# A change to a kernel

A Trainium2 kernel in Tile. Each change is traced through the code before it is run; then its result is given, and at the end why.

## The inputs

From the reference program:

~~~python
kernel_name = 'mk_macaron_d1_jaxref_r4_72aa84'
_drawn_inputs = setup_inputs
def setup_inputs(seed: int=0):
    np.random.seed(seed)
    _w = jnp.asarray
    def _L0_attn_setup():
        import jax, jax.numpy as jnp
        import numpy as np
        B, S, D = (2, 512, 512)
        N_HEADS, N_KV_HEADS = (16, 4)
        HEAD_DIM = D // N_HEADS
        def _apply_rope(xh, positions):
            Dh = xh.shape[-1]
            half = Dh // 2
            freqs = 1.0 / 10000.0 ** (jnp.arange(half, dtype=jnp.float32) / half)
            angles = positions[:, None].astype(jnp.float32) * freqs[None, :]
            cos, sin = (jnp.cos(angles), jnp.sin(angles))
            xp = xh.reshape(*xh.shape[:-1], half, 2)
            x0, x1 = (xp[..., 0], xp[..., 1])
            r0 = x0 * cos - x1 * sin
            r1 = x0 * sin + x1 * cos
            return jnp.stack([r0, r1], axis=-1).reshape(xh.shape)
        key = jax.random.key(seed)
        ks = jax.random.split(key, 5)
        x = jax.random.normal(ks[0], (B, S, D), dtype=jnp.float32)
        W_q = jax.random.normal(ks[1], (D, D), dtype=jnp.float32) * 0.02
        W_k = jax.random.normal(ks[2], (D, N_KV_HEADS * HEAD_DIM), dtype=jnp.float32) * 0.02
        W_v = jax.random.normal(ks[3], (D, N_KV_HEADS * HEAD_DIM), dtype=jnp.float32) * 0.02
        W_o = jax.random.normal(ks[4], (D, D), dtype=jnp.float32) * 0.02
        return {'x': x, 'W_q': W_q, 'W_k': W_k, 'W_v': W_v, 'W_o': W_o}
    _L0_attn_in = _L0_attn_setup()
    def _L0_ffn_setup():
        import jax, jax.numpy as jnp
        import numpy as np
        def _sparsify_2to4(h):
            B, S, I = h.shape
            g = h.reshape(B, S, I // 4, 4)
            a = jnp.abs(g)
            _, idx = jax.lax.top_k(a, 2)
            pos = jnp.arange(4)
            mask = (pos == idx[..., 0:1]) | (pos == idx[..., 1:2])
            return (g * mask.astype(g.dtype)).reshape(B, S, I)
        key = jax.random.key(seed)
        k1, k2, k3, k4 = jax.random.split(key, 4)
        B, S, H, I = (4, 512, 512, 2048)
        x = jax.random.normal(k1, (B, S, H), dtype=jnp.float32)
        w_gate = jax.random.normal(k2, (H, I), dtype=jnp.float32) / np.sqrt(H)
        w_up = jax.random.normal(k3, (H, I), dtype=jnp.float32) / np.sqrt(H)
        w_down = jax.random.normal(k4, (I, H), dtype=jnp.float32) / np.sqrt(I)
        return {'x': x, 'w_gate': w_gate, 'w_up': w_up, 'w_down': w_down}
    _L0_ffn_in = _L0_ffn_setup()
    _d = {'L0_attn_x': _L0_attn_in['x'], 'L0_attn_W_q': _L0_attn_in['W_q'], 'L0_attn_W_k': _L0_attn_in['W_k'], 'L0_attn_W_v': _L0_attn_in['W_v'], 'L0_attn_W_o': _L0_attn_in['W_o'], 'L0_ffn_w_gate': _L0_ffn_in['w_gate'], 'L0_ffn_w_up': _L0_ffn_in['w_up'], 'L0_ffn_w_down': _L0_ffn_in['w_down']}
    _x0 = _d['L0_attn_x']
    _d['L0_attn_x'] = jax.random.normal(jax.random.fold_in(jax.random.key(seed), 1), (8, 512, 512), dtype=_x0.dtype)
    del _x0
    return _d
def setup_inputs(seed=0):
    import zlib
    import numpy as np
    out = dict(_drawn_inputs(seed))
    spreads = {}
    factors = {'L0_attn_W_q': 8.0, 'L0_attn_W_k': 8.0, 'L0_attn_W_v': 5.002, 'L0_attn_W_o': 5.093}
    for name, (base, spread) in spreads.items():
        noise = np.random.default_rng([zlib.crc32(name.encode()), seed]).standard_normal(out[name].shape)
        drawn = base * np.exp(spread * noise) if base else spread * noise
        out[name] = jnp.asarray(drawn.astype(out[name].dtype))
    for name, factor in factors.items():
        out[name] = (out[name] * factor).astype(out[name].dtype)
    return out
~~~

## The kernel

This version passes the check below.

~~~python
import math
from contextlib import ExitStack
from functools import partial
import concourse.bass as bass
import concourse.tile as tile
from concourse import mybir
from concourse._compat import with_exitstack
from concourse.masks import make_identity
FP = mybir.dt.float32
BF = mybir.dt.bfloat16
AF = mybir.ActivationFunctionType
ALU = mybir.AluOpType
AX = mybir.AxisListType
PSUM = bass.MemoryType.PSUM
P = 128
N_HEADS, N_KV, HD = 16, 4, 32
EPS = 1e-5
SWAP = [i ^ 1 for i in range(32)]
@with_exitstack
def macaron_block(
    ctx: ExitStack,
    tc: tile.TileContext,
    x: bass.AP,
    w_gate: bass.AP,
    w_up: bass.AP,
    w_down: bass.AP,
    w_q: bass.AP,
    w_k: bass.AP,
    w_v: bass.AP,
    w_o: bass.AP,
    rope: bass.AP,
    out: bass.AP,
):
    nc = tc.nc
    B, S, D = x.shape
    ND = D // P
    NT = S // P
    NCH = w_gate.shape[0]
    KV = N_KV * HD
    HALF = S // 2
    const = ctx.enter_context(tc.tile_pool(name="const", bufs=1))
    dram = ctx.enter_context(tc.tile_pool(name="dram", bufs=1, space=bass.MemoryType.DRAM))
    xp = ctx.enter_context(tc.tile_pool(name="xp", bufs=1))
    xtp = ctx.enter_context(tc.tile_pool(name="xtp", bufs=2))
    hp = ctx.enter_context(tc.tile_pool(name="hp", bufs=3))
    ep = ctx.enter_context(tc.tile_pool(name="ep", bufs=2))
    wdp = ctx.enter_context(tc.tile_pool(name="wdp", bufs=3))
    sp = ctx.enter_context(tc.tile_pool(name="sp", bufs=1))
    wap = ctx.enter_context(tc.tile_pool(name="wap", bufs=1))
    qkvp = ctx.enter_context(tc.tile_pool(name="qkvp", bufs=1))
    pp = ctx.enter_context(tc.tile_pool(name="pp", bufs=2))
    work = ctx.enter_context(tc.tile_pool(name="work", bufs=4))
    small = ctx.enter_context(tc.tile_pool(name="small", bufs=3))
    ps_mm = ctx.enter_context(tc.tile_pool(name="ps_mm", bufs=3, space=PSUM))
    ps_sc = ctx.enter_context(tc.tile_pool(name="ps_sc", bufs=1, space=PSUM))
    ps_acc = ctx.enter_context(tc.tile_pool(name="ps_acc", bufs=1, space=PSUM))
    ident = const.tile([P, P], FP, name="ident")
    make_identity(nc, ident)
    identb = const.tile([P, P], BF, name="identb")
    nc.vector.tensor_copy(identb, ident)
    ones = const.tile([P, P], BF, name="ones")
    nc.vector.memset(ones, 1.0)
    ones32 = const.tile([P, HD], FP, name="ones32")
    nc.vector.memset(ones32, 1.0)
    minus_half = const.tile([P, 1], FP, name="minus_half")
    nc.vector.memset(minus_half, -0.5)
    tokens = []
    for b in range(B):
        between = [dram.tile([S, D], FP, name=f"x{i}_{b}") for i in (1, 2)]
        tokens.append([x[b], *between, out[b]])
    def load_x(b, i):
        xb = xp.tile([P, NT, D], FP, tag="x", name="x")
        for t in range(NT):
            nc.sync.dma_start(out=xb[:, t, :], in_=tokens[b][i][t * P : (t + 1) * P, :])
        return xb
    xs = {(0, 0): load_x(0, 0)}
    wg, wu = [], []
    for c in range(NCH):
        g = [const.tile([P, ND, P], FP, name=f"wg_{c}_{r}") for r in range(4)]
        u = [const.tile([P, ND, P], FP, name=f"wu_{c}_{r}") for r in range(4)]
        for r in range(4):
            nc.sync.dma_start(out=g[r], in_=w_gate[c, r])
            nc.sync.dma_start(out=u[r], in_=w_up[c, r])
        wg.append(g)
        wu.append(u)
    pieces = []
    for i in range(2):
        z = const.tile([P, NT, N_KV, HD], BF, name=f"z_{i}")
        nc.vector.memset(z, 0.0)
        pieces.append(z)
    n_copies = [0]
    def evacuate(dst, src):
        n_copies[0] += 1
        if n_copies[0] % 2:
            nc.scalar.copy(dst, src)
        else:
            nc.vector.tensor_copy(dst, src)
    def transposed(parts):
        kind = parts[0].dtype
        tr = ps_mm.tile([P, 4, P], kind, tag="mm", name="tr")
        for c, part in enumerate(parts):
            nc.tensor.transpose(tr[:, c, :], part, ident if kind == FP else identb)
        return tr
    def layernorm_t(xb, got, src=None):
        got["xT"] = xT = xtp.tile([P, ND, S], FP, tag="xT", name="xT")
        for t in range(NT):
            xn = work.tile([P, D], FP, tag="w", name="xn")
            if xb is None:
                nc.sync.dma_start(out=xn, in_=src[t * P : (t + 1) * P, :])
                xt = xn
            else:
                xt = xb[:, t, :]
            st = small.tile([P, 6], FP, tag="st", name="st")
            nc.vector.bn_stats(out=st, in_=xt)
            mv = small.tile([P, 2], FP, tag="mv", name="mv")
            nc.vector.bn_aggr(out=mv, in_=st)
            rs = small.tile([P, 3], FP, tag="rs", name="rs")
            va, r0, q = rs[:, 0:1], rs[:, 1:2], rs[:, 2:3]
            nc.gpsimd.tensor_scalar(va, mv[:, 1:2], EPS, None, ALU.add)
            nc.gpsimd.tensor_tensor(r0, va, minus_half, ALU.pow)
            for _ in range(2):
                nc.gpsimd.tensor_tensor(q, r0, r0, ALU.mult)
                nc.gpsimd.tensor_tensor(q, q, va, ALU.mult)
                nc.gpsimd.tensor_scalar(q, q, -0.5, 1.5, ALU.mult, ALU.add)
                nc.gpsimd.tensor_tensor(r0, r0, q, ALU.mult)
            nc.vector.tensor_scalar(xn, xt, mv[:, 0:1], r0, ALU.subtract, ALU.mult)
            yield 1
            tr = transposed([xn[:, c * P : (c + 1) * P] for c in range(ND)])
            evacuate(xT[:, :, t * P : (t + 1) * P], tr)
            yield 1
    def keep_two_of_four(h, sums=None, halves=(0, 1)):
        for half in halves:
            cols = slice(half * HALF, (half + 1) * HALF)
            hh = h[:, :, cols]
            a = sp.tile([P, 4, HALF], FP, tag="a", name="a")
            nc.scalar.activation(a, hh, AF.Abs)
            m = sp.tile([P, 8, HALF], BF, tag="m", name="m")
            g01, g23, g02, g13, g03, g12, s0, s1 = (m[:, i, :] for i in range(8))
            nc.vector.tensor_tensor(m[:, 0:2, :], a[:, 0:4:2, :], a[:, 1:4:2, :], ALU.is_ge)
            nc.vector.tensor_tensor(m[:, 2:4, :], a[:, 0:2, :], a[:, 2:4, :], ALU.is_ge)
            nc.vector.tensor_tensor(g03, a[:, 0, :], a[:, 3, :], ALU.is_ge)
            nc.vector.tensor_tensor(g12, a[:, 1, :], a[:, 2, :], ALU.is_ge)
            yield
            nc.vector.tensor_tensor(s0, g01, g02, ALU.add)
            nc.vector.tensor_tensor(s0, s0, g03, ALU.add)
            nc.vector.tensor_tensor(s1, g12, g13, ALU.add)
            nc.vector.tensor_tensor(s1, s1, g01, ALU.subtract)
            nc.vector.tensor_tensor(g02, g02, g12, ALU.add)
            nc.vector.tensor_tensor(g02, g23, g02, ALU.subtract)
            nc.vector.tensor_tensor(g03, g03, g13, ALU.add)
            nc.vector.tensor_tensor(g03, g03, g23, ALU.add)
            yield
            for r, (s, op, n) in enumerate(
                ((s0, ALU.is_ge, 2.0), (s1, ALU.is_ge, 1.0), (g02, ALU.is_ge, 0.0), (g03, ALU.is_le, 1.0))
            ):
                nc.vector.scalar_tensor_tensor(hh[:, r, :], s, n, hh[:, r, :], op, ALU.mult)
            if sums is not None:
                (h11, h21), (h12, h22) = ([h[:, i::2, :HALF], h[:, i::2, HALF:]] for i in range(2))
                if half == 0:
                    nc.gpsimd.tensor_tensor(sums[:, 2], h11, h12, ALU.add)
                else:
                    nc.gpsimd.tensor_tensor(sums[:, 1], h21, h22, ALU.add)
                    nc.gpsimd.tensor_tensor(sums[:, 0], h11, h22, ALU.add)
                    nc.gpsimd.tensor_tensor(h12, h12, h22, ALU.subtract)
                    nc.gpsimd.tensor_tensor(h21, h21, h11, ALU.subtract)
            yield
    sparsity = [iter(())]
    owed = []
    HD2 = D // 2
    PRODUCTS = (
        ("11", "12-22", ((0, 1, 1), (1, 1, 1))),
        ("11+12", "22", ((0, 0, -1), (0, 1, 1))),
        ("22", "21-11", ((0, 0, 1), (1, 0, 1))),
        ("21+22", "11", ((1, 0, 1), (1, 1, -1))),
        ("11+22", "11+22", ((0, 0, 1), (1, 1, 1))),
        ("12-22", "21+22", ((0, 0, 1),)),
        ("21-11", "11+12", ((1, 1, 1),)),
    )
    combined = {
        (g, name): dram.tile([P, 4, HD2], FP, name=f"wd_{g}_{i}")
        for g in range(NCH // 2)
        for i, name in enumerate(("11+22", "12-22", "21-11", "11+12", "21+22"))
    }
    def combine_down():
        for c in range(NCH):
            raw = pp.tile([P, 4, D], FP, tag="p", name="raw")
            nc.sync.dma_start(out=raw, in_=w_down[c])
            quarter = {f"{i + 1}{j + 1}": raw[:, i::2, j * HD2 : (j + 1) * HD2] for i in range(2) for j in range(2)}
            sums = wap.tile([P, 6, 2, HD2], FP, tag="wa", name="sums")
            for i, name in enumerate(("11+22", "12-22", "21-11", "11+12", "21+22")):
                op = ALU.add if name[2] == "+" else ALU.subtract
                nc.vector.tensor_tensor(sums[:, i], quarter[name[:2]], quarter[name[3:]], op)
                nc.sync.dma_start(out=combined[c // 2, name][:, c % 2 * 2 : c % 2 * 2 + 2, :], in_=sums[:, i])
            yield 1
    def down_weights(g, name):
        w = wdp.tile([P, 4, HD2], FP, tag="wd", name="wd")
        if (g, name) in combined:
            nc.sync.dma_start(out=w, in_=combined[g, name])
        else:
            i = int(name[0]) - 1
            for q in range(2):
                nc.sync.dma_start(
                    out=w[:, 2 * q : 2 * q + 2, :], in_=w_down[2 * g + q][:, i::2, i * HD2 : (i + 1) * HD2]
                )
        return w
    def ffn(b, final, last):
        xT = normed[b, final]["xT"]
        done = tokens[b][3 if final else 1]
        def store(xb, ts):
            for t in ts:
                nc.sync.dma_start(out=done[t * P : (t + 1) * P, :], in_=xb[:, t, :])
        def products(hs, g):
            operands = []
            def load():
                if len(operands) < len(PRODUCTS):
                    operands.append(down_weights(g, PRODUCTS[len(operands)][1]))
            def product(i):
                name, _, quarters = PRODUCTS[i]
                y = ps_mm.tile([P, 2, HD2], FP, tag="mm", name="y")
                for t in range(2):
                    for n in range(4):
                        h, e = hs[n // 2]
                        if name in ("11+22", "21+22", "11+12"):
                            part = e[:, ("11+22", "21+22", "11+12").index(name), n % 2, :]
                        else:
                            row, col = int(name[0]) - 1, int(name[1]) - 1
                            part = h[:, 2 * (n % 2) + col, row * HALF : (row + 1) * HALF]
                        nc.tensor.matmul(
                            out=y[:, t, :],
                            lhsT=part[:, t * P : (t + 1) * P],
                            rhs=operands[i][:, n, :],
                            start=(n == 0),
                            stop=(n == 3),
                        )
                load()
                xb = xs[b, final]
                for half, side, sign in quarters:
                    to = xb[:, 2 * half : 2 * half + 2, side * HD2 : (side + 1) * HD2]
                    nc.vector.scalar_tensor_tensor(to, y, 0.5 * sign, to, ALU.mult, ALU.add)
                if g == NCH // 2 - 1 and i >= 5:
                    store(xb, (0, 1) if i == 5 else (2, 3))
            for _ in range(3):
                load()
            return [partial(product, i) for i in range(len(PRODUCTS))]
        def down(h, w, c, t):
            xb = xs[b, final]
            y = ps_mm.tile([P, D], FP, tag="mm", name="y")
            for r in range(4):
                nc.tensor.matmul(
                    out=y, lhsT=h[:, r, t * P : (t + 1) * P], rhs=w[:, r, :], start=(r == 0), stop=(r == 3)
                )
            nc.vector.scalar_tensor_tensor(xb[:, t, :], y, 0.5, xb[:, t, :], ALU.mult, ALU.add)
            if c == NCH - 1:
                store(xb, (t,))
        def hidden(h, c, r, cols):
            n = cols.stop - cols.start
            gate = ps_mm.tile([P, n], FP, tag="mm", name="gate")
            up = ps_mm.tile([P, n], FP, tag="mm", name="up")
            for ps, w in ((gate, wg[c][r]), (up, wu[c][r])):
                for k in range(ND):
                    nc.tensor.matmul(
                        out=ps, lhsT=w[:, k, :], rhs=xT[:, k, cols], start=(k == 0), stop=(k == ND - 1)
                    )
                if ps is gate:
                    nc.scalar.activation(h[:, r, cols], gate, AF.Silu)
                else:
                    nc.vector.tensor_tensor(h[:, r, cols], h[:, r, cols], up, ALU.mult)
                yield n / S
        hs = []
        for c in range(NCH):
            plain = last and c >= NCH - 2
            parts = 2 if last and c == NCH - 1 else 1
            h = hp.tile([P, 4, S], FP, tag="h", name="h")
            if plain:
                w = pp.tile([P, 4, D], FP, tag="p", name="wd_plain")
                nc.sync.dma_start(out=w, in_=w_down[c])
                e = None
            else:
                e = ep.tile([P, 3, 2, HALF], FP, tag="e", name="e")
            for part in range(parts):
                cols = slice(part * S // parts, (part + 1) * S // parts)
                for r in range(4):
                    for groups in hidden(h, c, r, cols):
                        yield groups
                        next(sparsity[0], None)
                    if c % 2 == 0:
                        n = 0 if r == 0 else 2
                    elif part == 0 and r == 0:
                        n = 1
                    else:
                        n = 2 if part == parts - 1 and r in (1, 2) else 0
                    for y in owed[:n]:
                        y()
                        yield 1
                    del owed[:n]
                    if c == 1 and r == 1 and (b, final) not in xs:
                        xs[b, final] = load_x(b, 2 if final else 0)
                for _ in sparsity[0]:
                    pass
                sparsity[0] = keep_two_of_four(h, e, range(part * 2 // parts, (part + 1) * 2 // parts))
                next(sparsity[0])
            hs.append((h, e))
            if plain:
                owed.extend(partial(down, h, w, c, t) for t in range(NT))
            elif c % 2:
                owed.extend(products(hs[-2:], c // 2))
    def rotated(dst, ps, scale, cs):
        sw = work.tile([P, S], FP, tag="w", name="sw")
        nc.vector.stream_shuffle(sw, ps, SWAP)
        nc.vector.scalar_tensor_tensor(dst, ps, scale, cs[:, 0, :], ALU.mult, ALU.mult)
        nc.vector.scalar_tensor_tensor(sw, sw, scale, cs[:, 1, :], ALU.mult, ALU.mult)
        nc.vector.tensor_tensor(dst, dst, sw, ALU.add)
    def attention(b):
        wa = wap.tile([P, ND, D + 2 * KV], FP, tag="wa", name="wqkv")
        for src, at in ((w_k, D), (w_q, 0), (w_v, D + KV)):
            nc.sync.dma_start(
                out=wa[:, :, at : at + src.shape[1]], in_=src.rearrange("(c p) n -> p c n", p=P)
            )
        cs = pp.tile([P, 4, S], FP, tag="p", name="cs")
        nc.sync.dma_start(out=cs[:, :2, :], in_=rope.rearrange("a p s -> p a s"))
        got = {}
        yield from layernorm_t(None, got, tokens[b][1])
        xT = got["xT"]
        qT = qkvp.tile([P, ND, S], FP, tag="qT", name="qT")
        kT = qkvp.tile([P, S], FP, tag="kT", name="kT")
        v = qkvp.tile([P, NT, KV], FP, tag="v", name="v")
        def projected(dst, at, scale):
            ps = ps_mm.tile([P, S], FP, tag="mm", name="proj")
            for k in range(ND):
                nc.tensor.matmul(
                    out=ps, lhsT=wa[:, k, at : at + P], rhs=xT[:, k, :], start=(k == 0), stop=(k == ND - 1)
                )
            rotated(dst, ps, scale, cs)
        projected(kT, D, 1.0)
        yield 2
        for c in range(ND):
            projected(qT[:, c, :], c * P, 1.0 / math.sqrt(HD))
            yield 2
        vps = ps_mm.tile([P, NT, KV], FP, tag="mm", name="vps")
        for t in range(NT):
            for k in range(ND):
                nc.tensor.matmul(
                    out=vps[:, t, :],
                    lhsT=xT[:, k, t * P : (t + 1) * P],
                    rhs=wa[:, k, D + KV : D + 2 * KV],
                    start=(k == 0),
                    stop=(k == ND - 1),
                )
        nc.scalar.copy(v, vps)
        yield 2
        heads = [slice(kv * HD, (kv + 1) * HD) for kv in range(N_KV)]
        def scores(c, t, nm):
            sc = ps_sc.tile([P, N_KV, S], FP, tag="sc", name="sc")
            for kv, rows in enumerate(heads):
                nc.tensor.matmul(
                    out=sc[:, kv, :], lhsT=qT[rows, c, t * P : (t + 1) * P], rhs=kT[rows, :], start=True, stop=True
                )
            nc.vector.tensor_reduce(nm[:, t, :], sc, AX.X, ALU.max, negate=True)
        def in_pieces(c, nm):
            z = pieces[c % 2]
            nc.vector.tensor_copy(z[:, :, :, 0], nm)
            for i in (1, 2):
                nc.vector.tensor_tensor(nm, nm, z[:, :, :, i - 1], ALU.subtract)
                nc.vector.tensor_copy(z[:, :, :, i], nm)
        def pieces_by_row(c):
            tr = transposed([pieces[c % 2][:, t, :, :].rearrange("p h d -> p (h d)") for t in range(NT)])
            mT = small.tile([P, S], BF, tag="mT", name="mT", bufs=2)
            evacuate(mT, tr.rearrange("p t q -> p (t q)"))
            return mT
        def exponentials(c, t, mT):
            st = ps_sc.tile([P, N_KV, S], FP, tag="sc", name="st")
            for kv, rows in enumerate(heads):
                nc.tensor.matmul(
                    out=st[:, kv, :], lhsT=kT[rows, t * P : (t + 1) * P], rhs=qT[rows, c, :], start=True, stop=False
                )
            for kv in range(N_KV):
                rows = slice(kv * HD, kv * HD + 3)
                nc.tensor.matmul(out=st[:, kv, :], lhsT=ones[rows, :], rhs=mT[rows, :], start=False, stop=True)
            p = pp.tile([P, N_KV, S], FP, tag="p", name="p")
            nc.scalar.activation(p, st, AF.Exp)
            return p
        def weighted(t, ops, p, before):
            for kv, rows in enumerate(heads):
                nc.tensor.matmul(
                    out=ops[rows, :], lhsT=v[:, t, rows], rhs=p[:, kv, :], start=(t == 0), stop=(t == NT - 1)
                )
            if before is not None:
                nc.gpsimd.tensor_tensor(p, p, before, ALU.add)
        def divided(c, ops, p):
            den = ps_mm.tile([P, S], FP, tag="mm", name="den")
            for kv, rows in enumerate(heads):
                nc.tensor.matmul(out=den[rows, :], lhsT=ones32, rhs=p[:, kv, :], start=True, stop=True)
            rT = work.tile([P, S], FP, tag="w", name="rT")
            nc.vector.reciprocal(rT, den)
            nc.vector.tensor_tensor(qT[:, c, :], ops, rT, ALU.mult)
        def maxima():
            return small.tile([P, NT, N_KV], FP, tag="nm", name="nm")
        nm = maxima()
        for t in range(NT):
            scores(0, t, nm)
            yield 4
        in_pieces(0, nm)
        yield 4
        mT = pieces_by_row(0)
        last = None
        for c in range(ND):
            ops = None
            nm = maxima()
            p = before = None
            for t in range(NT):
                if t == 1 and last is not None:
                    divided(*last)
                    last = None
                if t:
                    if t == 1:
                        ops = ps_acc.tile([P, S], FP, tag="acc", name="ops")
                    weighted(t - 1, ops, p, before)
                if c + 1 < ND:
                    scores(c + 1, t, nm)
                yield 4
                before, p = p, exponentials(c, t, mT)
                yield 4
            weighted(NT - 1, ops, p, before)
            if c + 1 < ND:
                in_pieces(c + 1, nm)
                yield 4
                mT = pieces_by_row(c + 1)
            else:
                yield 4
            last = (c, ops, p)
        yield 4
        divided(*last)
        wo = wap.tile([P, ND, D + 2 * KV], FP, tag="wa", name="wo")
        nc.sync.dma_start(out=wo[:, :, :D], in_=w_o.rearrange("(c p) n -> p c n", p=P))
        for t in range(NT):
            xt = work.tile([P, D], FP, tag="w", name="xt")
            nc.sync.dma_start(out=xt, in_=tokens[b][1][t * P : (t + 1) * P, :])
            y = ps_mm.tile([P, D], FP, tag="mm", name="y")
            for k in range(ND):
                nc.tensor.matmul(
                    out=y, lhsT=qT[:, k, t * P : (t + 1) * P], rhs=wo[:, k, :D], start=(k == 0), stop=(k == ND - 1)
                )
            nc.vector.tensor_tensor(xt, y, xt, ALU.add)
            nc.sync.dma_start(out=tokens[b][2][t * P : (t + 1) * P, :], in_=xt)
            yield 2
    normed = {(b, i): {} for b in range(B) for i in range(2)}
    blocks = [(0, 0), (1, 0)]
    for b in range(2, B):
        blocks += [(b, 0), (b - 2, 1)]
    blocks += [(B - 2, 1), (B - 1, 1)]
    WIDTH = 8 * NCH + 7 * NCH // 2
    ATTENTION = 2 * NT + 2 * (ND + 2) + 4 * NT + 4 + ND * (8 * NT + 4) + 4 + 2 * NT
    def normalised(b, i):
        return layernorm_t(None, normed[b, i], tokens[b][2 * i])
    def place(b, i):
        return WIDTH * blocks.index((b, i))
    sides = []
    for b, i in blocks[1:]:
        sides.append((place(b, i) - 11, place(b, i) - 2, 2 * NT, partial(normalised, b, i)))
    at = 0
    for b in range(B):
        left = place(B - 1, 1) - 12 - at
        first = max(at, place(b, 0) + WIDTH + 19)
        if first % WIDTH > 26:
            first += WIDTH - first % WIDTH
        last = min(place(b, 1) - 12, max(at + left / (B - b), first + 1.4 * WIDTH))
        sides.append((first, last, ATTENTION, partial(attention, b)))
        at = last
    sides.append((8, 30, NCH, combine_down))
    sides.sort(key=lambda s: s[0])
    for _ in layernorm_t(xs[0, 0], normed[0, 0]):
        pass
    n, running = 7.0, []
    for b, i in blocks:
        for groups in ffn(b, i, (b, i) == blocks[-1]):
            n += groups
            while sides and sides[0][0] <= n:
                first, last, weight, stage = sides.pop(0)
                running.append([first, last, weight, stage(), 0.0])
            for side in list(running):
                first, last, weight, stage, done = side
                due = weight * min(1.0, (n - first) / (last - first))
                while side[4] < due:
                    step = next(stage, None)
                    if step is None:
                        running.remove(side)
                        break
                    side[4] += step
    for i, y in enumerate(owed):
        for _ in sparsity[0] if i == 2 else ():
            pass
        y()
def _rope_tables(seq):
    import numpy as np
    half = HD // 2
    freqs = np.float32(1.0) / np.float32(10000.0) ** (np.arange(half, dtype=np.float32) / np.float32(half))
    angles = np.arange(seq, dtype=np.float32)[None, :] * np.repeat(freqs, 2)[:, None]
    sign = np.where(np.arange(HD) % 2 == 0, np.float32(-1), np.float32(1))[:, None]
    tables = np.stack([np.cos(angles), sign * np.sin(angles)])
    return np.ascontiguousarray(np.tile(tables, (1, P // HD, 1)).astype(np.float32))
def kernel(**inputs):
    import numpy as np
    import concourse.bacc as bacc
    from concourse.bass_utils import run_bass_kernel_spmd
    def given(name):
        return np.asarray(inputs[name])
    x = given("L0_attn_x")
    B, S, D = x.shape
    def by_groups(w):
        ff = w.shape[1]
        w = w.reshape(D // P, P, ff // (4 * P), P, 4)
        return w.transpose(2, 4, 1, 0, 3)
    w_down = given("L0_ffn_w_down")
    laid_out = {
        "x": x,
        "w_gate": by_groups(given("L0_ffn_w_gate")),
        "w_up": by_groups(given("L0_ffn_w_up")),
        "w_down": w_down.reshape(w_down.shape[0] // (4 * P), P, 4, D),
        "w_q": given("L0_attn_W_q"),
        "w_k": given("L0_attn_W_k"),
        "w_v": given("L0_attn_W_v"),
        "w_o": given("L0_attn_W_o"),
        "rope": _rope_tables(S),
    }
    nc = bacc.Bacc("TRN2", target_bir_lowering=False, num_devices=1)
    arrays, args = {}, []
    for name, a in laid_out.items():
        a = np.ascontiguousarray(a)
        arrays[f"in_{name}"] = a
        args.append(nc.dram_tensor(f"in_{name}", a.shape, mybir.dt.from_np(a.dtype), kind="ExternalInput").ap())
    args.append(nc.dram_tensor("out_0", (B, S, D), FP, kind="ExternalOutput").ap())
    with tile.TileContext(nc) as tc:
        macaron_block(tc, *args)
    r = run_bass_kernel_spmd(nc, [arrays], core_ids=[0])
    return r.results[0]["out_0"]
~~~

## The check

Each version is built for the chip and then run in the instruction-level simulator with its race detector on. The run must end, and the outputs must be finite and agree with the reference within bounds. A version can fail by a data race, a semaphore race, a deadlock, NaN or inf, wrong values, a read of memory that it has not written, or a refusal by the build. The simulator fills memory that was never written with NaN and refuses most reads of bytes that still belong to an earlier tile. Tile gives a tile its slot at its first write; tiles of one tag take their slots in the order in which the code first writes them, while other ready work may be reordered; a deadlock over slots is found when the kernel is built.

## Change 1, to the kernel above

~~~diff
--- before.py
+++ after.py
@@ -49,21 +49,13 @@
     wap = ctx.enter_context(tc.tile_pool(name="wap", bufs=1))
     qkvp = ctx.enter_context(tc.tile_pool(name="qkvp", bufs=1))
     pp = ctx.enter_context(tc.tile_pool(name="pp", bufs=2))
-    work = ctx.enter_context(tc.tile_pool(name="work", bufs=4))
-    small = ctx.enter_context(tc.tile_pool(name="small", bufs=3))
+    xnp = ctx.enter_context(tc.tile_pool(name="xnp", bufs=4))
+    work = ctx.enter_context(tc.tile_pool(name="work", bufs=2))
+    small = ctx.enter_context(tc.tile_pool(name="small", bufs=4))
     ps_mm = ctx.enter_context(tc.tile_pool(name="ps_mm", bufs=3, space=PSUM))
     ps_sc = ctx.enter_context(tc.tile_pool(name="ps_sc", bufs=1, space=PSUM))
     ps_acc = ctx.enter_context(tc.tile_pool(name="ps_acc", bufs=1, space=PSUM))
-    ident = const.tile([P, P], FP, name="ident")
-    make_identity(nc, ident)
-    identb = const.tile([P, P], BF, name="identb")
-    nc.vector.tensor_copy(identb, ident)
-    ones = const.tile([P, P], BF, name="ones")
-    nc.vector.memset(ones, 1.0)
-    ones32 = const.tile([P, HD], FP, name="ones32")
-    nc.vector.memset(ones32, 1.0)
-    minus_half = const.tile([P, 1], FP, name="minus_half")
-    nc.vector.memset(minus_half, -0.5)
+    ctx.enter_context(tc.manual_schedule())
     tokens = []
     for b in range(B):
         between = [dram.tile([S, D], FP, name=f"x{i}_{b}") for i in (1, 2)]
@@ -83,39 +75,44 @@
             nc.sync.dma_start(out=u[r], in_=w_up[c, r])
         wg.append(g)
         wu.append(u)
+    ident = const.tile([P, P], FP, name="ident")
+    make_identity(nc, ident)
+    minus_half = const.tile([P, 1], FP, name="minus_half")
+    nc.vector.memset(minus_half, -0.5)
+    ones = const.tile([P, P], BF, name="ones")
+    nc.vector.memset(ones, 1.0)
+    ones32 = const.tile([P, HD], FP, name="ones32")
+    nc.vector.memset(ones32, 1.0)
+    dummy = const.tile([P, 1], FP, name="dummy")
+    nc.vector.memset(dummy, 0.0)
     pieces = []
     for i in range(2):
         z = const.tile([P, NT, N_KV, HD], BF, name=f"z_{i}")
         nc.vector.memset(z, 0.0)
         pieces.append(z)
-    n_copies = [0]
-    def evacuate(dst, src):
-        n_copies[0] += 1
-        if n_copies[0] % 2:
-            nc.scalar.copy(dst, src)
-        else:
-            nc.vector.tensor_copy(dst, src)
+    identb = const.tile([P, P], BF, name="identb")
+    def function(f):
+        nc.scalar.activation(dummy, dummy, f)
     def transposed(parts):
         kind = parts[0].dtype
         tr = ps_mm.tile([P, 4, P], kind, tag="mm", name="tr")
         for c, part in enumerate(parts):
             nc.tensor.transpose(tr[:, c, :], part, ident if kind == FP else identb)
         return tr
-    def layernorm_t(xb, got, src=None):
+    def layernorm_t(got, tag, src=None, xb=None):
         got["xT"] = xT = xtp.tile([P, ND, S], FP, tag="xT", name="xT")
+        xn, scale, shift = [], [], []
         for t in range(NT):
-            xn = work.tile([P, D], FP, tag="w", name="xn")
+            xn.append(xnp.tile([P, D], FP, tag=tag, name="xn"))
             if xb is None:
-                nc.sync.dma_start(out=xn, in_=src[t * P : (t + 1) * P, :])
-                xt = xn
-            else:
-                xt = xb[:, t, :]
+                nc.sync.dma_start(out=xn[t], in_=src[t * P : (t + 1) * P, :])
+        def moments(t):
             st = small.tile([P, 6], FP, tag="st", name="st")
-            nc.vector.bn_stats(out=st, in_=xt)
+            nc.vector.bn_stats(out=st, in_=xn[t] if xb is None else xb[:, t, :])
             mv = small.tile([P, 2], FP, tag="mv", name="mv")
             nc.vector.bn_aggr(out=mv, in_=st)
-            rs = small.tile([P, 3], FP, tag="rs", name="rs")
-            va, r0, q = rs[:, 0:1], rs[:, 1:2], rs[:, 2:3]
+            rs = small.tile([P, 4], FP, tag="rs", name="rs")
+            va, r0, q, nb = rs[:, 0:1], rs[:, 1:2], rs[:, 2:3], rs[:, 3:4]
             nc.gpsimd.tensor_scalar(va, mv[:, 1:2], EPS, None, ALU.add)
             nc.gpsimd.tensor_tensor(r0, va, minus_half, ALU.pow)
             for _ in range(2):
@@ -123,37 +120,80 @@
                 nc.gpsimd.tensor_tensor(q, q, va, ALU.mult)
                 nc.gpsimd.tensor_scalar(q, q, -0.5, 1.5, ALU.mult, ALU.add)
                 nc.gpsimd.tensor_tensor(r0, r0, q, ALU.mult)
-            nc.vector.tensor_scalar(xn, xt, mv[:, 0:1], r0, ALU.subtract, ALU.mult)
-            yield 1
-            tr = transposed([xn[:, c * P : (c + 1) * P] for c in range(ND)])
-            evacuate(xT[:, :, t * P : (t + 1) * P], tr)
-            yield 1
+            nc.gpsimd.tensor_tensor(nb, mv[:, 0:1], r0, ALU.mult)
+            nc.gpsimd.tensor_scalar(nb, nb, -1.0, None, ALU.mult)
+            scale.append(r0)
+            shift.append(nb)
+        def normalise(t):
+            nc.scalar.activation(
+                xn[t], xn[t] if xb is None else xb[:, t, :], AF.Identity, bias=shift[t], scale=scale[t]
+            )
+        def turn(t):
+            tr = transposed([xn[t][:, c * P : (c + 1) * P] for c in range(ND)])
+            if t % 2 and xb is not None:
+                nc.vector.tensor_copy(xT[:, :, t * P : (t + 1) * P], tr)
+            else:
+                nc.scalar.copy(xT[:, :, t * P : (t + 1) * P], tr)
+        if xb is None:
+            yield 2
+            yield 2
+            for pair in range(3):
+                if pair:
+                    normalise(2 * pair - 2)
+                    normalise(2 * pair - 1)
+                if pair < 2:
+                    moments(2 * pair)
+                    moments(2 * pair + 1)
+                yield 1
+                if pair:
+                    turn(2 * pair - 2)
+                    turn(2 * pair - 1)
+                    if pair == 2:
+                        yield 2
+        else:
+            for t in range(NT):
+                moments(t)
+            for t in range(NT):
+                normalise(t)
+                turn(t)
+    thin = {"steps": iter(()), "halves": 2}
     def keep_two_of_four(h, sums=None, halves=(0, 1)):
+        thin["halves"] = halves[0]
+        def magnitudes(half):
+            a = sp.tile([P, 4, HALF], FP, tag="a", name="a")
+            nc.scalar.activation(a, h[:, :, half * HALF : (half + 1) * HALF], AF.Abs)
+            return a
+        a = magnitudes(halves[0])
         for half in halves:
-            cols = slice(half * HALF, (half + 1) * HALF)
-            hh = h[:, :, cols]
-            a = sp.tile([P, 4, HALF], FP, tag="a", name="a")
-            nc.scalar.activation(a, hh, AF.Abs)
+            hh = h[:, :, half * HALF : (half + 1) * HALF]
+            yield
             m = sp.tile([P, 8, HALF], BF, tag="m", name="m")
             g01, g23, g02, g13, g03, g12, s0, s1 = (m[:, i, :] for i in range(8))
             nc.vector.tensor_tensor(m[:, 0:2, :], a[:, 0:4:2, :], a[:, 1:4:2, :], ALU.is_ge)
+            yield
             nc.vector.tensor_tensor(m[:, 2:4, :], a[:, 0:2, :], a[:, 2:4, :], ALU.is_ge)
+            yield
             nc.vector.tensor_tensor(g03, a[:, 0, :], a[:, 3, :], ALU.is_ge)
             nc.vector.tensor_tensor(g12, a[:, 1, :], a[:, 2, :], ALU.is_ge)
+            if half != halves[-1]:
+                a = magnitudes(half + 1)
             yield
             nc.vector.tensor_tensor(s0, g01, g02, ALU.add)
+            nc.vector.tensor_tensor(s1, g12, g13, ALU.add)
             nc.vector.tensor_tensor(s0, s0, g03, ALU.add)
-            nc.vector.tensor_tensor(s1, g12, g13, ALU.add)
             nc.vector.tensor_tensor(s1, s1, g01, ALU.subtract)
+            yield
             nc.vector.tensor_tensor(g02, g02, g12, ALU.add)
+            nc.vector.tensor_tensor(g03, g03, g13, ALU.add)
             nc.vector.tensor_tensor(g02, g23, g02, ALU.subtract)
-            nc.vector.tensor_tensor(g03, g03, g13, ALU.add)
             nc.vector.tensor_tensor(g03, g03, g23, ALU.add)
             yield
             for r, (s, op, n) in enumerate(
                 ((s0, ALU.is_ge, 2.0), (s1, ALU.is_ge, 1.0), (g02, ALU.is_ge, 0.0), (g03, ALU.is_le, 1.0))
             ):
                 nc.vector.scalar_tensor_tensor(hh[:, r, :], s, n, hh[:, r, :], op, ALU.mult)
+                if r == 1:
+                    yield
             if sums is not None:
                 (h11, h21), (h12, h22) = ([h[:, i::2, :HALF], h[:, i::2, HALF:]] for i in range(2))
                 if half == 0:
@@ -163,8 +203,13 @@
                     nc.gpsimd.tensor_tensor(sums[:, 0], h11, h22, ALU.add)
                     nc.gpsimd.tensor_tensor(h12, h12, h22, ALU.subtract)
                     nc.gpsimd.tensor_tensor(h21, h21, h11, ALU.subtract)
-            yield
-    sparsity = [iter(())]
+            thin["halves"] = half + 1
+    def advance(steps):
+        for _ in range(steps):
+            next(thin["steps"], None)
+    def need(halves):
+        while thin["halves"] < halves and next(thin["steps"], "end") != "end":
+            pass
     owed = []
     HD2 = D // 2
     PRODUCTS = (
@@ -176,18 +221,21 @@
         ("12-22", "21+22", ((0, 0, 1),)),
         ("21-11", "11+12", ((1, 1, 1),)),
     )
+    SUMS = ("11+22", "12-22", "21-11", "11+12", "21+22")
     combined = {
         (g, name): dram.tile([P, 4, HD2], FP, name=f"wd_{g}_{i}")
         for g in range(NCH // 2)
-        for i, name in enumerate(("11+22", "12-22", "21-11", "11+12", "21+22"))
+        for i, name in enumerate(SUMS)
     }
     def combine_down():
         for c in range(NCH):
             raw = pp.tile([P, 4, D], FP, tag="p", name="raw")
             nc.sync.dma_start(out=raw, in_=w_down[c])
+            yield 2
+            yield 2
             quarter = {f"{i + 1}{j + 1}": raw[:, i::2, j * HD2 : (j + 1) * HD2] for i in range(2) for j in range(2)}
             sums = wap.tile([P, 6, 2, HD2], FP, tag="wa", name="sums")
-            for i, name in enumerate(("11+22", "12-22", "21-11", "11+12", "21+22")):
+            for i, name in enumerate(SUMS):
                 op = ALU.add if name[2] == "+" else ALU.subtract
                 nc.vector.tensor_tensor(sums[:, i], quarter[name[:2]], quarter[name[3:]], op)
                 nc.sync.dma_start(out=combined[c // 2, name][:, c % 2 * 2 : c % 2 * 2 + 2, :], in_=sums[:, i])
@@ -241,7 +289,7 @@
                     store(xb, (0, 1) if i == 5 else (2, 3))
             for _ in range(3):
                 load()
-            return [partial(product, i) for i in range(len(PRODUCTS))]
+            return [(1 if i < 2 else 2, partial(product, i)) for i in range(len(PRODUCTS))]
         def down(h, w, c, t):
             xb = xs[b, final]
             y = ps_mm.tile([P, D], FP, tag="mm", name="y")
@@ -280,36 +328,25 @@
             for part in range(parts):
                 cols = slice(part * S // parts, (part + 1) * S // parts)
                 for r in range(4):
-                    for groups in hidden(h, c, r, cols):
-                        yield groups
-                        next(sparsity[0], None)
-                    if c % 2 == 0:
-                        n = 0 if r == 0 else 2
-                    elif part == 0 and r == 0:
-                        n = 1
-                    else:
-                        n = 2 if part == parts - 1 and r in (1, 2) else 0
-                    for y in owed[:n]:
-                        y()
-                        yield 1
-                    del owed[:n]
-                    if c == 1 and r == 1 and (b, final) not in xs:
-                        xs[b, final] = load_x(b, 2 if final else 0)
-                for _ in sparsity[0]:
-                    pass
-                sparsity[0] = keep_two_of_four(h, e, range(part * 2 // parts, (part + 1) * 2 // parts))
-                next(sparsity[0])
+                    yield from hidden(h, c, r, cols)
+                    if part == parts - 1:
+                        n = (0, 2, 2, 3)[r] if c % 2 == 0 else (0, 2, 2, 0)[r]
+                        for halves, y in owed[:n]:
+                            need(halves)
+                            y()
+                            yield 1
+                        del owed[:n]
+                if c == 0 and (b, final) not in xs:
+                    xs[b, final] = load_x(b, 2 if final else 0)
+                advance(20)
+                thin["steps"] = keep_two_of_four(h, e, range(part * 2 // parts, (part + 1) * 2 // parts))
+                advance(1)
             hs.append((h, e))
             if plain:
-                owed.extend(partial(down, h, w, c, t) for t in range(NT))
+                owed.extend((1 + t // 2, partial(down, h, w, c, t)) for t in range(NT))
             elif c % 2:
                 owed.extend(products(hs[-2:], c // 2))
-    def rotated(dst, ps, scale, cs):
-        sw = work.tile([P, S], FP, tag="w", name="sw")
-        nc.vector.stream_shuffle(sw, ps, SWAP)
-        nc.vector.scalar_tensor_tensor(dst, ps, scale, cs[:, 0, :], ALU.mult, ALU.mult)
-        nc.vector.scalar_tensor_tensor(sw, sw, scale, cs[:, 1, :], ALU.mult, ALU.mult)
-        nc.vector.tensor_tensor(dst, dst, sw, ALU.add)
+    heads = [slice(kv * HD, (kv + 1) * HD) for kv in range(N_KV)]
     def attention(b):
         wa = wap.tile([P, ND, D + 2 * KV], FP, tag="wa", name="wqkv")
         for src, at in ((w_k, D), (w_q, 0), (w_v, D + KV)):
@@ -319,7 +356,7 @@
         cs = pp.tile([P, 4, S], FP, tag="p", name="cs")
         nc.sync.dma_start(out=cs[:, :2, :], in_=rope.rearrange("a p s -> p a s"))
         got = {}
-        yield from layernorm_t(None, got, tokens[b][1])
+        yield from layernorm_t(got, "xa", tokens[b][1])
         xT = got["xT"]
         qT = qkvp.tile([P, ND, S], FP, tag="qT", name="qT")
         kT = qkvp.tile([P, S], FP, tag="kT", name="kT")
@@ -330,12 +367,16 @@
                 nc.tensor.matmul(
                     out=ps, lhsT=wa[:, k, at : at + P], rhs=xT[:, k, :], start=(k == 0), stop=(k == ND - 1)
                 )
-            rotated(dst, ps, scale, cs)
+            sw = work.tile([P, S], FP, tag="w", name="sw")
+            nc.vector.stream_shuffle(sw, ps, SWAP)
+            nc.vector.scalar_tensor_tensor(dst, ps, scale, cs[:, 0, :], ALU.mult, ALU.mult)
+            nc.vector.scalar_tensor_tensor(sw, sw, scale, cs[:, 1, :], ALU.mult, ALU.mult)
+            nc.vector.tensor_tensor(dst, dst, sw, ALU.add)
         projected(kT, D, 1.0)
-        yield 2
         for c in range(ND):
             projected(qT[:, c, :], c * P, 1.0 / math.sqrt(HD))
-            yield 2
+            if c % 2 == 0:
+                yield 1
         vps = ps_mm.tile([P, NT, KV], FP, tag="mm", name="vps")
         for t in range(NT):
             for k in range(ND):
@@ -347,8 +388,9 @@
                     stop=(k == ND - 1),
                 )
         nc.scalar.copy(v, vps)
-        yield 2
-        heads = [slice(kv * HD, (kv + 1) * HD) for kv in range(N_KV)]
+        wo = wap.tile([P, ND, D + 2 * KV], FP, tag="wa", name="wo")
+        nc.sync.dma_start(out=wo[:, :, :D], in_=w_o.rearrange("(c p) n -> p c n", p=P))
+        yield 1
         def scores(c, t, nm):
             sc = ps_sc.tile([P, N_KV, S], FP, tag="sc", name="sc")
             for kv, rows in enumerate(heads):
@@ -365,7 +407,7 @@
         def pieces_by_row(c):
             tr = transposed([pieces[c % 2][:, t, :, :].rearrange("p h d -> p (h d)") for t in range(NT)])
             mT = small.tile([P, S], BF, tag="mT", name="mT", bufs=2)
-            evacuate(mT, tr.rearrange("p t q -> p (t q)"))
+            nc.scalar.copy(mT, tr.rearrange("p t q -> p (t q)"))
             return mT
         def exponentials(c, t, mT):
             st = ps_sc.tile([P, N_KV, S], FP, tag="sc", name="st")
@@ -377,64 +419,67 @@
                 rows = slice(kv * HD, kv * HD + 3)
                 nc.tensor.matmul(out=st[:, kv, :], lhsT=ones[rows, :], rhs=mT[rows, :], start=False, stop=True)
             p = pp.tile([P, N_KV, S], FP, tag="p", name="p")
+            function(AF.Exp)
             nc.scalar.activation(p, st, AF.Exp)
+            function(AF.Silu)
             return p
-        def weighted(t, ops, p, before):
+        def weighted(t, ops, p):
             for kv, rows in enumerate(heads):
                 nc.tensor.matmul(
                     out=ops[rows, :], lhsT=v[:, t, rows], rhs=p[:, kv, :], start=(t == 0), stop=(t == NT - 1)
                 )
+        def summed(p, before):
             if before is not None:
-                nc.gpsimd.tensor_tensor(p, p, before, ALU.add)
+                nc.vector.tensor_tensor(p, p, before, ALU.add)
         def divided(c, ops, p):
             den = ps_mm.tile([P, S], FP, tag="mm", name="den")
             for kv, rows in enumerate(heads):
                 nc.tensor.matmul(out=den[rows, :], lhsT=ones32, rhs=p[:, kv, :], start=True, stop=True)
             rT = work.tile([P, S], FP, tag="w", name="rT")
-            nc.vector.reciprocal(rT, den)
+            nc.scalar.activation(rT, den, AF.Ln)
+            nc.scalar.activation(rT, rT, AF.Exp, scale=-1.0)
+            function(AF.Silu)
             nc.vector.tensor_tensor(qT[:, c, :], ops, rT, ALU.mult)
         def maxima():
             return small.tile([P, NT, N_KV], FP, tag="nm", name="nm")
         nm = maxima()
         for t in range(NT):
             scores(0, t, nm)
-            yield 4
+            yield 1
         in_pieces(0, nm)
-        yield 4
-        mT = pieces_by_row(0)
+        yield 1
         last = None
         for c in range(ND):
-            ops = None
+            mT = pieces_by_row(c)
             nm = maxima()
             p = before = None
             for t in range(NT):
-                if t == 1 and last is not None:
-                    divided(*last)
-                    last = None
                 if t:
                     if t == 1:
                         ops = ps_acc.tile([P, S], FP, tag="acc", name="ops")
-                    weighted(t - 1, ops, p, before)
+                    weighted(t - 1, ops, p)
                 if c + 1 < ND:
                     scores(c + 1, t, nm)
-                yield 4
+                if t:
+                    summed(p, before)
+                elif last is not None:
+                    divided(*last)
+                yield 0 if t else 1
                 before, p = p, exponentials(c, t, mT)
-                yield 4
-            weighted(NT - 1, ops, p, before)
+                yield 2
+            weighted(NT - 1, ops, p)
             if c + 1 < ND:
                 in_pieces(c + 1, nm)
-                yield 4
-                mT = pieces_by_row(c + 1)
-            else:
-                yield 4
+            summed(p, before)
             last = (c, ops, p)
-        yield 4
+            yield 0
+        xts = []
+        for t in range(NT):
+            xts.append(xnp.tile([P, D], FP, tag="xa", name="xt"))
+            nc.sync.dma_start(out=xts[t], in_=tokens[b][1][t * P : (t + 1) * P, :])
         divided(*last)
-        wo = wap.tile([P, ND, D + 2 * KV], FP, tag="wa", name="wo")
-        nc.sync.dma_start(out=wo[:, :, :D], in_=w_o.rearrange("(c p) n -> p c n", p=P))
-        for t in range(NT):
-            xt = work.tile([P, D], FP, tag="w", name="xt")
-            nc.sync.dma_start(out=xt, in_=tokens[b][1][t * P : (t + 1) * P, :])
+        yield 2
+        for t, xt in enumerate(xts):
             y = ps_mm.tile([P, D], FP, tag="mm", name="y")
             for k in range(ND):
                 nc.tensor.matmul(
@@ -442,53 +487,53 @@
                 )
             nc.vector.tensor_tensor(xt, y, xt, ALU.add)
             nc.sync.dma_start(out=tokens[b][2][t * P : (t + 1) * P, :], in_=xt)
-            yield 2
+            if t % 2:
+                yield 1
     normed = {(b, i): {} for b in range(B) for i in range(2)}
     blocks = [(0, 0), (1, 0)]
     for b in range(2, B):
         blocks += [(b, 0), (b - 2, 1)]
     blocks += [(B - 2, 1), (B - 1, 1)]
     WIDTH = 8 * NCH + 7 * NCH // 2
-    ATTENTION = 2 * NT + 2 * (ND + 2) + 4 * NT + 4 + ND * (8 * NT + 4) + 4 + 2 * NT
-    def normalised(b, i):
-        return layernorm_t(None, normed[b, i], tokens[b][2 * i])
+    NORM = 6
+    ATTENTION = NORM + 3 + NT + 1 + ND * (2 * NT + 1) + 1 + 2
     def place(b, i):
         return WIDTH * blocks.index((b, i))
-    sides = []
+    sides = [(9, 25, 3 * NCH, combine_down)]
     for b, i in blocks[1:]:
-        sides.append((place(b, i) - 11, place(b, i) - 2, 2 * NT, partial(normalised, b, i)))
+        sides.append((place(b, i) - 12, place(b, i) - 2, NORM, partial(layernorm_t, normed[b, i], "xf", tokens[b][2 * i])))
     at = 0
     for b in range(B):
-        left = place(B - 1, 1) - 12 - at
-        first = max(at, place(b, 0) + WIDTH + 19)
+        left = place(B - 1, 1) - 13 - at
+        first = max(at, place(b, 0) + WIDTH + 17)
         if first % WIDTH > 26:
             first += WIDTH - first % WIDTH
-        last = min(place(b, 1) - 12, max(at + left / (B - b), first + 1.4 * WIDTH))
+        last = min(place(b, 1) - 13, max(at + left / (B - b), first + 1.4 * WIDTH))
+        assert last - first > ATTENTION
         sides.append((first, last, ATTENTION, partial(attention, b)))
         at = last
-    sides.append((8, 30, NCH, combine_down))
     sides.sort(key=lambda s: s[0])
-    for _ in layernorm_t(xs[0, 0], normed[0, 0]):
+    for _ in layernorm_t(normed[0, 0], "xf", xb=xs[0, 0]):
         pass
+    nc.scalar.copy(identb, ident)
     n, running = 7.0, []
     for b, i in blocks:
         for groups in ffn(b, i, (b, i) == blocks[-1]):
             n += groups
             while sides and sides[0][0] <= n:
-                first, last, weight, stage = sides.pop(0)
-                running.append([first, last, weight, stage(), 0.0])
+                first, last, steps, stage = sides.pop(0)
+                running.append([first, last, steps, stage(), 0])
+            steps = 2
             for side in list(running):
-                first, last, weight, stage, done = side
-                due = weight * min(1.0, (n - first) / (last - first))
-                while side[4] < due:
-                    step = next(stage, None)
-                    if step is None:
+                if side[4] < side[2] * min(1.0, (n - side[0]) / (side[1] - side[0])):
+                    side[4] += 1
+                    steps = min(steps, next(side[3]))
+                    if side[4] == side[2]:
+                        assert next(side[3], None) is None
                         running.remove(side)
-                        break
-                    side[4] += step
-    for i, y in enumerate(owed):
-        for _ in sparsity[0] if i == 2 else ():
-            pass
+            advance(steps)
+    for halves, y in owed:
+        need(halves)
         y()
 def _rope_tables(seq):
     import numpy as np
~~~

### Trace

1. The diff hunk by hunk.
- Pools: new `xnp` (bufs=4), `work` 4 to 2, `small` 3 to 4, and `manual_schedule()` is entered.
- Constants move below the weight loads; `dummy` is new and `identb` is written later by ScalarE.
- `evacuate` is removed. `layernorm_t` uses `xnp` tags "xf" and "xa", and normalises on ScalarE with a fourth column `nb`.
- `keep_two_of_four` has more yields, with `thin`, `advance` and `need`.
- `combine_down` makes three yields per trip.
- `owed` carries the halves needed; `load_x` moves to the end of c == 0.
- Attention: `wo` is loaded early, the sum of `p` moves to VectorE, the reciprocal becomes Ln then Exp, and `xts` takes tag "xa".
- Driver: one step per side per trip, with asserts on counts.

2. Step counts. `layernorm_t` without `xb` yields 2, 2, then once for each of three pairs, then 2: six, equal to `NORM`. `combine_down` yields 3 × 4 = 12. Attention yields 6, then c=0 and c=2 plus one after `wo` (3), then 4, 1, 4 × 9, 1, 2: 53, equal to `ATTENTION`. `assert next(side[3], None) is None` holds.

3. Windows. NCH = 4 and WIDTH = 46. For b=0: first 63, last 125, length 62. For b=1: 125 % 46 = 33, so first 138, last about 203.9. For b=5: 440.4 % 46 = 26.4, so first 460, last 524.4. For b=7: first 615, last 677, length 62. b=2, 3, 4 and 6 give 72 to 79. `assert last - first > ATTENTION` holds everywhere.

4. Is `combined` written before it is read? Group 0 is loaded at the end of c=1, n=23. The sixth step, which writes c=1's sums, runs when 5 < 0.75(n-9), at n=16. c=3's sums run at n=24, before the end of c=3. Program order gives the RAW dependency.

5. Thinning. Each half has five plain yields and one at `r == 1`, so 12 for two halves; `advance(20)` finishes them. `advance(1)` sets `thin["halves"]` to 0. Product 0 reads quarter 11 and product 1 reads `11+12`, both from half 0, with need 1; the others need 2. At c == 0, (0,2,2,3) drains all seven products. In the last block c=3, `need(2)` on the part-0 generator simply exhausts it, since c=2's thinning ended at the earlier `advance(20)`. The final four `down` calls see halves 1 and then 2. Values are complete.

6. `hp` has three slots. In the next block's c=0 the live tiles are h2, h3 and the new h; all products are owed and issued by r=3, so c=1's h has a slot. `xp` has one slot: `load_x` at the end of c=0 follows the stores of products 5 and 6. No cycle.

7. `pp` has two slots. At t=2 the live tiles are p0 and p1; `summed(p, before)` precedes `exponentials`, freeing p0. At a change of c, `divided(*last)` at t=0 comes before `exponentials(c, 0, mT)`. `ps_acc` is taken at t=1, after that read. `weighted(t - 1, ops, p)` is traced before `summed` overwrites p, so the numerator uses the unsummed values.

8. `xtp` has two slots. The latest attention start within a block is about 20 (b=2), and its projections end by about 34. The next block's first `turn` comes at about place-5, or 41, so its slot comes free earlier in program order.

9. `small`: the `xb` path makes four `rs` tiles before normalising, and bufs=4 holds them. In the paired path two are live per stage. Is `identb` read before it is written? `nc.scalar.copy(identb, ident)` precedes every bf16 transpose in `pieces_by_row`. `dummy` is set by a memset before the first `function`.

10. Operands. ScalarE takes `[P,1]` fp32 `bias` and `scale` and may read PSUM `den`; GpSimd touches only `small` tiles in SBUF. The PSUM total is 3 + 4 + 1 = 8 banks, unchanged.

11. SBUF space, bytes per partition, small tiles padded to 32.
- const: weights 32 × 2048 = 65536; `ident` 512, `identb` 256, `ones` 256, `ones32` 128, `minus_half` 32, `dummy` 32, two z 2048. Sum 68800.
- xp 8192; xtp 16384; hp 24576; ep 2 × 6144 = 12288; wdp 3 × 4096 = 12288.
- sp 4096 + 4096 = 8192; wap 4 × 768 × 4 = 12288; qkvp 8192 + 2048 + 2048 = 12288; pp 16384.
- xnp: two tags × 4 × 2048 = 16384; work 2 × 2048 = 4096.
- small: st, mv, rs 3 × 4 × 32 = 384; mT 2048; nm 4 × 64 = 256. Sum 2688.

Running: 68800, 76992, 93376, 117952, 130240, 142528, 150720, 163008, 175296, 191680, 208064, 212160, 214848.

12. The limit. The Trainium skill's SBUF page gives 224 KiB active per partition less 16 KiB of DMA-descriptor scratch: 208 KiB, or 212992 bytes. 214848 exceeds it by 1856. Could padding explain the excess? The seven large-tile pools, `work`, `xnp` and the weights alone are 204 KiB = 208896, leaving 4096. Unpadded, the rest is 512+256+256+128+4+4+2048 = 3208 and 96+32+64+2048+256 = 2496, in all 5704, still over.

13. Does the same sum fit the passing version? Without `xnp` and `dummy`, with `work` at 8192 and `small` at 288 + 2048 + 192 = 2528, it is 202368, which fits. The growth is 12480, nearly all from the two four-slot tags of `xnp`. All pools are entered on `ctx` and live together, so none of the space is shared.

14. Weighing. The ordering, slot and value questions closed. The space excess is schedule-independent and is met at build, before simulation. The uncertainty is that the figure is given as about 208 KiB and the excess is under 2 KiB. The forecast is that the build refuses for lack of SBUF.

Verdict before the run: the build refuses it (chance of passing: 27 in 100).

### Result

The version was refused by the build.

~~~text
ValueError: Not enough space for pool "small" with 2.625 kb per partition, max_allocated=0 in MemoryType.SB. There was 0.65625 kb per partition left
  Pool allocated at kernel.py:54
  line 578, in kernel: macaron_block(tc, *args)
~~~

## Trying a fix

Steps 11 and 12 found this. Pool `small` needs 2.625 kb, step 11's 2688 bytes; 672 remain, so 2016 are missing. A repair must free that without shrinking `xnp`'s four-tile groups; halving `work` frees 2048, since `sw` and `rT` never outlive their step.

~~~diff
--- before.py
+++ after.py
@@ -51,5 +51,5 @@
     pp = ctx.enter_context(tc.tile_pool(name="pp", bufs=2))
     xnp = ctx.enter_context(tc.tile_pool(name="xnp", bufs=4))
-    work = ctx.enter_context(tc.tile_pool(name="work", bufs=2))
+    work = ctx.enter_context(tc.tile_pool(name="work", bufs=1))
     small = ctx.enter_context(tc.tile_pool(name="small", bufs=4))
     ps_mm = ctx.enter_context(tc.tile_pool(name="ps_mm", bufs=3, space=PSUM))
~~~

The space left becomes 672 + 2048 = 2720 bytes against 2688, a margin of 32. Tag "w" holds only `sw` and `rT`; each has its last read before the next one's first write in program order, so one slot cannot deadlock. The risks are the thin margin and a slot or value fault in the manually ordered schedule that the build refusal hid. The recounted slot orders close, so passing is likely. Chance of passing: 80 in 100.

The patched version produced NaN or inf.

~~~text
NonfiniteError: dt.float32@dummy_203_set:[[1, 128], [1, 1]]_acted has 128 nonfinite elements, 100%
~~~

### A second try, on top of the first

The space fault is gone: the build accepted the version, and a value fault that it hid now shows. The message names the activation's result on `dummy`, nonfinite in all 128 elements, one per partition. `function(f)` reads and writes `dummy`, so each call feeds on the last. From the memset 0.0, `exponentials` applies Exp then Silu: 1, 0.73, then about 2.08, 1.85, then 6.3, 6.3, then about 550, 550. The fifth Exp, at c=1 and t=0, overflows fp32; the Silu in `divided` just before it changes little. The change's `nc.scalar.activation(dummy, dummy, f)` set this off. A repair can give every call a fixed, written, finite input and keep the call. `minus_half` is such a [P, 1] tile, never rewritten, and costs no space, with only 32 bytes spare.

~~~diff
--- before.py
+++ after.py
@@ -93,5 +93,5 @@
     identb = const.tile([P, P], BF, name="identb")
     def function(f):
-        nc.scalar.activation(dummy, dummy, f)
+        nc.scalar.activation(dummy, minus_half, f)
     def transposed(parts):
         kind = parts[0].dtype
~~~

Each call now gives about 0.61 for Exp or -0.19 for Silu, whatever came before, and no line reads `dummy` afterwards. `minus_half` is set by a memset ahead of every call, is the same shape and dtype, and is only read elsewhere. No tile is added, so the space total stands. What remains is a later fault in the outputs, such as the Ln then Exp reciprocal, whose positive sums should be harmless. Chance of passing: 88 in 100.

The patched version passed the check.

The run confirms both hunks together, though the patched version was not run on a chip. The first hunk got past the build in its own run; the second was run only on top of it. The patch cures both faults. It gives up the second `work` slot, so a new `sw` or `rT` waits for the last one's final read. `nc.vector.memset(dummy, 0.0)` is now redundant, and no other `function` line needs mending.

## Why change 1 failed

Two rules decide the case. By the code, all SBUF pools are entered on `ctx` and stay live together, so their padded bytes per partition must fit at once. The passing kernel was protected by having no `xnp`: its sum was 12480 bytes lower, as `xnp` adds 16384, `dummy` 32 and `small` 160, while `work` returns 4096.

The second rule comes from the check, which wants finite values, and here it objected to a scratch tile that no output reads. An activation made only to select a function still computes a value. If its output is also its input, each call continues a recurrence, and a finite first value does not bound the later ones. The passing kernel had no `function` and no `dummy`, so it had no such recurrence.

On a chip. The build refuses this version, so no program exists and nothing reaches a chip.

The trace in hindsight. The forecast was right. Steps 11 and 12 decided it by adding the pools in bytes, and the result settles step 14's doubt over "about 208 KiB".

Step 12, "exceeds it by 1856": the builder is short by 2016. The trace's sum leaves 832 before `small`, the message 672. The source of those 160 bytes is not printed; they may be unlisted use or a lower limit.

Step 12, "seven large-tile pools": 208896 needs nine, xp, xtp, hp, ep, wdp, sp, wap, qkvp and pp.

Step 5, "five plain yields" and "12 for two halves": there are six plain yields plus the one at `r == 1`, so seven per half and 14 in all. `advance(20)` still finishes them.

Step 10, "GpSimd touches only `small` tiles in SBUF": it also reads `minus_half`, and in `keep_two_of_four` it reads and writes `h` and writes `sums`. These too are SBUF tiles, so GpSimd still has no operand in PSUM there.

Step 14, "The ordering, slot and value questions closed": the value question was open. Step 9 looked only at the memset before the first `function` and did not follow `dummy` through repeated calls. The build refusal hid this until the first try. The patched version passed with the printed order of slots and steps, so those held in the run.

To carry over. When a change adds or enlarges tiles, tags or slots in a kernel whose SBUF pools all live together, add every pool in bytes with slots and padding, down to the last pool entered. When the margin is within a few hundred bytes, treat the usable limit as approximate. Where an instruction writes the tile it reads and is called repeatedly, follow its value over several calls, even if nothing uses the result.
